# A change to a kernel

A Trainium2 kernel in raw Bass. Each change is traced through the code before it is run; then its result is given, and at the end why.

## The inputs

The reference program's inputs, by name, type and shape:

~~~text
x: float32 [4096, 128]
adj: float32 [4096, 4096]
L0_gnn_kernel: float32 [128, 128]
L0_gnn_bias: float32 [128]
L0_gnn_beta: float32 [4096]
L1_gnn_H_v: float32 [128, 1]
L2_gnn_W: float32 [128, 256]
L2_gnn_b: float32 [128]
L3_gnn_Wq: float32 [128, 128]
L3_gnn_bq: float32 [128]
L3_gnn_Wk: float32 [128, 128]
L3_gnn_bk: float32 [128]
L3_gnn_Wv: float32 [128, 128]
L3_gnn_bv: float32 [128]
L3_gnn_Ws: float32 [128, 128]
L3_gnn_bs: float32 [128]
L3_gnn_Wb: float32 [384, 1]
~~~

## The kernel

This version passes the check below. Parts that the changes do not touch are left out, as marked.

~~~python
from contextlib import ExitStack
import numpy as np
import concourse.bass as bass
from concourse import mybir
F32 = mybir.dt.float32
BF16 = mybir.dt.bfloat16
I32 = mybir.dt.int32
ALU = mybir.AluOpType
ACT = mybir.ActivationFunctionType
AX = mybir.AxisListType
P = 128
N = 4096
T = N // P
# ... lines 14 to 18 left out
H = 4
C = P // H
NC = N // P
QC = 4
# ... lines 23 to 28 stand in the diff
SCALE = float(np.float32(1.0) / np.float32(np.sqrt(C)))
def build(nc, x, adj_rows, k0, b0, beta, hv, w2, b2, wq, bq, wkvs, bkvs, wb, out, h1_table, h2_table, kv_table, adj_table):
    ctx = ExitStack()
    with ctx:
        def sb(name, shape, dt=F32):
            return ctx.enter_context(nc.sbuf_tensor(name, shape, dt))
        def sem(name):
            return ctx.enter_context(nc.semaphore(name))
        x_sb = sb("x_sb", [P, T, P])
# ... lines 38 to 42 left out
        ident = sb("ident", [P, P])
# ... lines 44 to 46 left out
        w2_sb = sb("w2_sb", [P, 2, P])
# ... lines 48 to 54 left out
        wb_bc = sb("wb_bc", [P, 3 * P])
        hv_bc = sb("hv_bc", [P, P])
        hmask = sb("hmask", [P, H])
        h_t = sb("h_t", [P, 2, P + 1])
# ... lines 59 to 61 left out
        work = sb("work", [P, 31240])
# ... lines 63 to 71 left out
        seen = sb("seen", [P, TB, T])
# ... lines 73 to 79 stand in the diff
        chunk = sb("chunk", [P, TB, T], BF16)
        more = sb("more", [P, TB, NP])
        ends4 = sb("ends4", [P, TB])
        last_end = sb("last_end", [P, 1])
# ... lines 84 to 90 stand in the diff
        qval = sb("qval", [P, 4, 3])
        qdiag = sb("qdiag", [P, 3, P])
        quad_col = sb("quad_col", [P, 3 * P], I32)
# ... lines 94 to 101 left out
        upd = work[:, 22528:23040].rearrange("p (t f) -> p t f", t=TB)
        upd2 = work[:, 23040:23552].rearrange("p (t f) -> p t f", t=TB)
        inv = work[:, 23552:23556]
# ... lines 105 to 144 stand in the diff
        link_q = sem("link_q")
# ... lines 146 to 148 left out
        bounds_ready = sem("bounds_ready")
# ... lines 150 to 152 left out
        qv_ready = sem("qv_ready")
# ... lines 154 to 162 stand in the diff
        lgT_ready = sem("lgT_ready")
        lg_done = sem("lg_done")
        mx_ready = {k: sem(f"mx_ready{k}") for k in (1, 3)}
        e_ready = {k: sem(f"e_ready{k}") for k in (1, 3)}
        al_ready = {k: sem(f"al_ready{k}") for k in (1, 3)}
# ... lines 168 to 170 left out
        pv_done = {k: sem(f"pv_done{k}") for k in (1, 2, 3)}
        pv_read = {k: sem(f"pv_read{k}") for k in (1, 2, 3)}
        w_done = sem("w_done")
# ... lines 174 to 184 left out
        z_ready = sem("z_ready")
# ... lines 186 to 201 stand in the diff
        slot_summed = [sem(f"slot_summed{q}") for q in range(NQ)]
# ... lines 203 to 220 left out
        def wait(eng, s, value):
            if isinstance(value, int) and value <= 0:
                return
            eng.wait_ge(s, value)
        def settle(eng):
            eng.nop(nofuse=True)
        def each_tile(eng, body, n=T):
            body(0, 0)
            body(1, 1)
# ... lines 230 to 240 stand in the diff
            def __init__(self, dve, s, per, turn=0):
                self.dve, self.s, self.per, self.base, self.n = dve, s, per, per * turn, 0
            def __call__(self, ins):
                self.n += 1
                assert self.n <= self.per
                ins.then_inc(self.s, 1)
                self.dve.wait_ge(self.s, self.base + self.n)
                settle(self.dve)
            def end(self):
                assert self.n == self.per, self.n
        @block.sync
        def _(sp):
            sp.dma_start(x_sb[:, :, :], x.rearrange("(t p) f -> p t f", p=P)).then_inc(ld, 16)
# ... lines 254 to 271 left out
            with sp.Fori(1, NB) as nb:
                for q in range(NQ):
                    sp.wait_ge(slot_used[q] if q < NQ - 1 else agg_done, nb)
                    sp.wait_ge(slot_summed[q], nb)
                    sp.dma_start(ring[:, q, :, :], block_rows(nb, q)).then_inc(slot_full[q], 16)
            sp.wait_ge(cst, 7)
            for table, width in ((h1_table, P + 1), (h2_table, P), (kv_table, 2 * P)):
                for lo in range(0, width, P):
                    hi = min(width, lo + P)
                    sp.dma_start(table[N:N + 1, lo:hi], zeros[0:1, 0:hi - lo]).then_inc(pads, 16)
            def store_rows(k):
# ... lines 283 to 285 left out
                with sp.Fori(0, T // 2) as i:
                    for b in range(2):
                        sp.wait_ge(ready, 2 * i + b + 1)
                        sp.dma_start(table[bass.ds((2 * i + b) * P, P), :], row[:, b, :]).then_inc(row_stored[k][b], 16)
            def adj_read(eng, k, q):
# ... lines 291 to 304 stand in the diff
            load_adj(1)
# ... lines 306 to 309 left out
            with sp.Fori(0, 4) as i:
                sp.wait_ge(state_reset[3], 8 * i + 10)
                sp.dma_start(out[bass.ds(i * (N // 4), N // 4), :].rearrange("(t p) f -> p t f", p=P),
                             x_sb[:, bass.ds(8 * i, 8), :]).then_inc(fin_out, 16)
            sp.wait_ge(fin_out, 64)
        @block.gpsimd
        def _(pool):
            for s in primed:
                pool.sem_inc(s, 1)
            nc.gpsimd.iota(iota_s[:, :, :], [[1, P], [0, T]], 0, 0, True).then_inc(iotas, 1)
            nc.gpsimd.iota(iota_c[:, :, :], [[1, NC], [0, T]], 0, 0, True).then_inc(iotas, 1)
            nc.gpsimd.iota(iota_m[:, :], [[1, T]], 0, 0, True).then_inc(iotas, 1)
            nc.gpsimd.iota(iota_p[:, :], [[1, 1]], 0, 1, True).then_inc(iotas, 1)
# ... lines 323 to 332 stand in the diff
            nc.gpsimd.memset(ident[:, :], 0.0).then_inc(cst, 1)
# ... lines 334 to 339 left out
            nc.gpsimd.affine_select(out=hmask[:, :], in_=hmask[:, :], compare_op=ALU.is_ge, fill=0.0,
                                    base=0, pattern=[[-C, H]], channel_multiplier=1).then_inc(cst, 1)
            pool.wait_ge(cst, 6)
            nc.gpsimd.affine_select(out=hmask[:, :], in_=hmask[:, :], compare_op=ALU.is_ge, fill=0.0,
                                    base=C - 1, pattern=[[C, H]], channel_multiplier=-1).then_inc(cst, 1)
            nc.gpsimd.memset(node_idx[:, T, :], N).then_inc(padded, 1)
            nc.gpsimd.memset(adj_idx[:, T, :], ZERO_ROW).then_inc(padded, 1)
# ... lines 347 to 353 stand in the diff
                    nc.gpsimd.tensor_copy(stage[:, 0, :], adj_idx[:, bass.ds(t, 1), bass.ds(QC * j, QC)]
# ... lines 355 to 357 left out
                    for c in range(QC):
                        nc.gpsimd.indirect_dma_start(
                            out=ag[:, c, :], out_offset=None, in_=adj_rows,
                            in_offset=bass.IndirectOffsetOnAxis(ap=stage[:, 0, c:c + 1], axis=0)).then_inc(ag_full, 16)
# ... lines 362 to 372 left out
            pool.wait_ge(bounds_ready, 2)
            gather_adj(T)
# ... lines 375 to 381 stand in the diff
                    pool.wait_ge(staged[k], q + 1)
                    settle(pool)
                    for c in range(QC):
# ... lines 385 to 399 stand in the diff
        @block.scalar
        def _(act):
            def normalise(k):
# ... lines 403 to 405 left out
                def relu(t, b):
                    if k in (0, 2, 3):
                        wait(act, tr_done[k], t - 1)
# ... lines 409 to 414 left out
                    nc.scalar.activation(h_t[:, b, 0:P], x_sb[:, t, :], ACT.Relu, bias=nmean[:, bass.ds(t, 1)],
                                         scale=rstd[:, bass.ds(t, 1)]).then_inc(ht_ready[k], 1)
# ... lines 417 to 420 left out
            with act.Fori(0, NB) as nb:
                act.wait_ge(agg_done, nb + 1)
# ... lines 423 to 456 stand in the diff
                    nc.scalar.activation(eT[:, c, :, :], ps[:, 5, :].rearrange("p (h n) -> p h n", h=H),
                                         ACT.Copy).then_inc(eT_out[3], 1)
                act.wait_ge(pv_done[3], q + 3)
                act.wait_ge(o_done, q + 1)
# ... lines 461 to 475 stand in the diff
                ins.then_inc(stat_done[k], 1)
            def moments(k, count):
                if count is not None:
                    dve.wait_ge(stat_done[k], count)
# ... lines 480 to 495 left out
            def node_terms(k):
                def tile(t, b):
                    dve.wait_ge(ht_ready[k], t + 1)
                    if k == 0:
# ... lines 500 to 506 stand in the diff
                    dve.wait_ge(tr_done[k], t + 1)
                    wait(dve, proj_done[k], t - 1)
                    nc.vector.tensor_copy(hT[:, b, :], ps[:, b, 0:P]).then_inc(hT_ready[k], 1)
                    dve.wait_ge(proj_done[k], t + 1)
# ... lines 511 to 563 left out
            def lists(nb, j):
# ... lines 565 to 573 left out
                link(nc.vector.scalar_tensor_tensor(idxf[:, 1, :], got[:, 0, :], float(TB), idxf[:, 1, :], ALU.mult, ALU.add))
                nc.vector.tensor_tensor(node_idx[:, n, :], idxf[:, 0, :], got[:, 1, :], ALU.add)
                nc.vector.scalar_tensor_tensor(adj_idx[:, n, :], got[:, 1, :], float(T * TB), idxf[:, 1, :], ALU.mult,
# ... lines 577 to 583 stand in the diff
                link(nc.vector.tensor_tensor(qcmp[:, :, :], ends_in, nums, ALU.is_le))
                link(nc.vector.tensor_reduce(tile, qcmp[:, :, :], AX.X, ALU.add))
# ... lines 586 to 596 left out
                for n, (v, table) in enumerate(((col, quad_col), (tile, quad_tile), (last, quad_last))):
                    if n:
                        dve.wait_ge(qv_done, n)
                    for c in range(3):
                        ins = nc.vector.tensor_scalar(qdiag[:, c, :], ident[:, :], v[:, c:c + 1], None, ALU.mult)
# ... lines 602 to 610 stand in the diff
                if q == 0:
# ... lines 612 to 651 left out
            nc.vector.memset(bounds[:, 0:1], 0.0).then_inc(bounds_ready, 1)
            dve.wait_ge(bounds_ready, 1)
# ... lines 654 to 661 left out
            lists(NB - 1, 1)
# ... lines 663 to 669 stand in the diff
            number_quads()
            old, best, total, want = sm[:, 0:1], sm[:, 1:2], sm[:, 2:3], sm[:, 3:4]
            def reset(k, turn):
                m, tot = (sm[:, 0:1], sm[:, 2:3]) if k == 1 else (sm[:, 0:4], sm[:, 8:12])
                nc.vector.memset(acc, 0.0)
                nc.vector.memset(tot, 0.0)
# ... lines 676 to 687 stand in the diff
                for c in range(QC):
# ... lines 689 to 742 stand in the diff
                dve.wait_ge(pv_read[2], q + 3)
                settle(dve)
                with dve.If(quad_value(dve, quad_last, q, 1) == 1):
                    t = quad_value(dve, quad_tile, q, T - 1)
                    link = Link(dve, link_e[2], 2, t)
                    dve.wait_ge(w_done, t + 1)
                    nc.vector.tensor_copy(aggS, acc).then_inc(agg_ready, 1)
# ... lines 750 to 772 stand in the diff
                nc.vector.tensor_tensor(qz[:, b, :, :], qT[:, bass.ds(t * P, P)].rearrange("p (a n) -> p a n", a=1)
                                        .to_broadcast([P, H, P]), hmask[:, :].rearrange("p (h a) -> p h a", a=1)
                                        .to_broadcast([P, H, P]), ALU.mult).then_inc(qz_ready, 1)
                dve.wait_ge(agT_done, q + 2)
                dve.wait_ge(s_read, H * q + 1)
                nc.vector.tensor_scalar(neg, ps[:, 1, :], 0.0, NEG, ALU.is_equal, ALU.mult).then_inc(neg_ready, 1)
                dve.wait_ge(neg_ready, q + 2)
                if not isinstance(q, int):
                    dve.wait_ge(eT_done[3], QC * q - QC + 1)
                for h in range(H):
                    dve.wait_ge(s_done, H * q + h + 2)
                    settle(dve)
# ... lines 785 to 791 stand in the diff
                link(nc.vector.tensor_tensor(best3, old3, want3[:, b, :], ALU.max))
                nc.vector.tensor_scalar(nbest[:, b, :], best3, -SCALE, None, ALU.mult)
                link(nc.vector.tensor_tensor(grown[:, b, :], old3, best3, ALU.subtract))
# ... lines 795 to 801 stand in the diff
                    dve.wait_ge(pv_done[3], q + 2)
                    nc.vector.tensor_copy(eT[:, c, :, :], ps[:, 6, :].rearrange("p (h n) -> p h n", h=H)).then_inc(eT_outd, 1)
                dve.wait_ge(al_ready[3], q + 2)
                dve.wait_ge(e_ready[3], H * q + H + 2)
                link(nc.vector.tensor_tensor(total3, total3, alpha[:, b, :], ALU.mult))
                link(nc.vector.tensor_tensor(total3, total3, part[:, b, :], ALU.add))
                heads = acc.rearrange("p (h c) -> p h c", h=H)
                link(nc.vector.tensor_tensor(heads, heads, per_head(alpha[:, b, :]), ALU.mult))
                link.end()
                dve.wait_ge(o_done, q + 2)
                nc.vector.tensor_tensor(acc, acc, ps[:, 7, P:2 * P], ALU.add).then_inc(pv_read[3], 1)
                dve.wait_ge(pv_read[3], q + 3)
                settle(dve)
            def finish3(t):
# ... lines 816 to 819 left out
                link(nc.vector.tensor_copy(fin, xr[:, t, :]))
                link(nc.vector.tensor_tensor(o.rearrange("p (c h) -> p h c", h=H), acc.rearrange("p (h c) -> p h c", h=H),
# ... lines 822 to 828 stand in the diff
                        link(ins)
                ins.then_inc(z_ready, 1)
# ... lines 831 to 855 stand in the diff
# ... lines 856 to 860 left out
                    wait(pe, hT_ready[k], t - 1)
                    nc.tensor.transpose(ps[:, b, 0:P], h_t[:, b, 0:P], ident[:, :]).then_inc(tr_done[k], 1)
                    pe.wait_ge(hT_ready[k], t + 1)
# ... lines 864 to 924 left out
            mm(ps[:, 6, 0:P], zeros[:, :], ident[:, :], start=False, stop=True).then_inc(mean_done, 1)
            for n in range(3):
                pe.wait_ge(qv_ready, n + 1)
                if n:
                    pe.wait_ge(link_q, 12 + n)
# ... lines 930 to 983 stand in the diff
                ins.then_inc(agT_done, 1)
                pe.wait_ge(kT_out, q + 2)
                pe.wait_ge(qz_ready, q + 2)
# ... lines 987 to 994 stand in the diff
                    pe.wait_ge(eT_outd if c % 2 else eT_out[3], 2 * q + c // 2 + 1)
                    for h in range(H):
                        ins = nc.tensor.transpose(ps[:, 5 + c % 2, h * P:(h + 1) * P], e[:, b, h, c * P:(c + 1) * P],
                                                  ident[:, :])
                    ins.then_inc(eT_done[3], 1)
                pe.wait_ge(pv_read[3], q + 2)
                for h in range(H):
                    for c in range(QC):
                        if h == 0:
                            pe.wait_ge(eT_outd if c % 2 else eT_out[3], 2 * q + c // 2 + 2)
                        ins = mm(ps[C * h:C * h + C, 7, 0:P], kvg[:, b, c, P + C * h:P + C * h + C], eT[:, c, h, :],
                                 start=(c == 0), stop=(c == QC - 1))
# ... lines 1007 to 1014 stand in the diff
# ... lines 1015 to 1028 left out
    out = nc.dram_tensor("out_x", (N, P), F32, kind="ExternalOutput").ap()
# ... lines 1030 to 1036 stand in the diff
    return r.results[0]["out_x"]
~~~

## The check

Each version is built for the chip and then run in the instruction-level simulator with its race detector on. The run must end, and the outputs must be finite and agree with the reference within bounds. A version can fail by a data race, a semaphore race, a deadlock, NaN or inf, wrong values, a read of memory that it has not written, or a refusal by the build. The simulator fills memory that was never written with NaN and refuses most reads of bytes that still belong to an earlier tile. The race detector takes semaphore waits and drains, with what follows from them, as order. Queue order serves between TensorE's matmuls and transposes, except in the row-tile case below; on another engine it does not order a compute instruction's write after an earlier compute instruction's read, whatever the distance. It also counts as data races, when nothing orders them, two engines on one PSUM bank and 32-partition quadrant, reads included; two matmuls from different row tiles of one tiling mode into one bank and quadrant; and two Pool instructions in which different Q7 cores both read or both write the same 16 partitions, the cores being counted from each operand's start partition. A wait on an engine's compute instruction covers its earlier compute instructions. Most reads of SBUF or PSUM bytes last written under another tensor's name are refused, padding included.

## Change 1, to the kernel above

~~~diff
--- before.py
+++ after.py
@@ -23,6 +23,9 @@
 QW = QC * P
 NP = N // QW
 QUADS = T * NP
+NBUF = 3
+STEPS = -(-QUADS // NBUF)
+BEHIND = NBUF + 1
 ZERO_ROW = NB * P * T * TB
 EPS = 1e-5
 NEG = -1e30
@@ -73,7 +76,7 @@
         flag = sb("flag", [P, TB, T], BF16)
         pos = sb("pos", [P, TB, T])
         run = sb("run", [P, TB, T])
-        stage = sb("stage", [P, 2, QC], I32)
+        stage = sb("stage", [P, NBUF, QC], I32)
         posi = sb("posi", [P, TB, T], I32)
         sloti = sb("sloti", [P, TB, T], I32)
         slot = sb("slot", [P, TB, T], BF16)
@@ -84,7 +87,9 @@
         quads = sb("quads", [P, TB])
         ends = sb("ends", [P, T + 1])
         bounds = sb("bounds", [P, T + 2], I32)
-        halves = sb("halves", [P, 2], I32)
+        step_at = sb("step_at", [P, STEPS])
+        steps = sb("steps", [P, 1])
+        stepsi = sb("stepsi", [P, 1], I32)
         qnum = sb("qnum", [P, 3])
         qnum1 = sb("qnum1", [P, 3])
         qcmp = sb("qcmp", [P, 3, T])
@@ -105,40 +110,30 @@
         ag = work[:, 30728:31240].rearrange("p (c n) -> p c n", c=QC)
         onehot = work[:, 23560:27656].bitcast(BF16).rearrange("p (b s m) -> p b s m", b=2, s=P)
         coded = work[:, 27656:30728].bitcast(BF16).rearrange("p (b v c m) -> p b v c m", b=2, v=3, c=NC)
-        ac = work[:, 0:1024].rearrange("p (b c n) -> p b c n", b=2, c=QC)
-        hg = work[:, 1024:3088].rearrange("p (b c f) -> p b c f", b=2, c=QC, f=258)
-        hg1 = work[:, 1024:2056].rearrange("p (b c f) -> p b c f", b=2, c=QC)
-        hg2 = work[:, 1024:2048].rearrange("p (b c f) -> p b c f", b=2, c=QC)
-        kvg = work[:, 1024:3072].rearrange("p (b c f) -> p b c f", b=2, c=QC)
-        neg = work[:, 3088:3600]
-        lgT = work[:, 3600:4624].rearrange("p (b c n) -> p b c n", b=2, c=QC)
-        e = work[:, 4624:8720].rearrange("p (b h m) -> p b h m", b=2, h=H)
-        eT = work[:, 8720:10768].rearrange("p (c h n) -> p c h n", c=QC, h=H)
-        kT = work[:, 10768:11280]
-        qz = work[:, 11280:12304].rearrange("p (b h n) -> p b h n", b=2, h=H)
-        acc = work[:, 12304:12432]
-        outT = work[:, 12432:12560]
-        o = work[:, 12560:12688]
-        dif = work[:, 12688:12816]
-        junk = work[:, 12816:13328]
-        fin = work[:, 13328:13456]
-        hmean = work[:, 13456:13584]
-        sm = work[:, 13584:13712]
-        aggS = work[:, 13712:13840]
-        kvrow = work[:, 13840:14352].rearrange("p (b f) -> p b f", b=2)
+        ac = work[:, 0:1536].rearrange("p (b c n) -> p b c n", b=NBUF, c=QC)
+        hg1 = work[:, 1536:3084].rearrange("p (b c f) -> p b c f", b=NBUF, c=QC)
+        hg2 = work[:, 1536:3072].rearrange("p (b c f) -> p b c f", b=NBUF, c=QC)
+        kvg = work[:, 1536:4608].rearrange("p (b c f) -> p b c f", b=NBUF, c=QC)
+        neg = work[:, 4608:5120]
+        lgT = work[:, 5120:6656].rearrange("p (b c n) -> p b c n", b=NBUF, c=QC)
+        e = work[:, 6656:12800].rearrange("p (b h m) -> p b h m", b=NBUF, h=H)
+        eT = work[:, 12800:14848].rearrange("p (c h n) -> p c h n", c=QC, h=H)
+        kT = work[:, 14848:15360]
+        acc, outT, o, dif, fin, hmean, sm, aggS = (work[:, 15360 + P * n:15360 + P * n + P] for n in range(8))
+        qz = work[:, 16384:17920].rearrange("p (b h n) -> p b h n", b=NBUF, h=H)
+        junk = work[:, 24576:24704]
+        kvrow = work[:, 24704:25216].rearrange("p (b f) -> p b f", b=2)
         qT = work[:, 20480:24576]
         xr = h_sb
         ps = ctx.enter_context(nc.psum_tensor("ps", [P, 8, 512], F32))
         ld = sem("ld")
         iotas = sem("iotas")
-        seen_done = sem("seen_done")
         flag_ready = sem("flag_ready")
         place_done = sem("place_done")
         place_read = sem("place_read")
         coded_ready = sem("coded_ready")
         list_done = sem("list_done")
         list_read = sem("list_read")
-        lists_ready = sem("lists_ready")
         link_i = sem("link_i")
         link_t = sem("link_t")
         link_l = sem("link_l")
@@ -154,9 +149,9 @@
         qv_done = sem("qv_done")
         tables_ready = sem("tables_ready")
         row_stored = {k: [sem(f"row_stored{k}_{b}") for b in range(2)] for k in (1, 2, 3)}
-        ac_full = {k: [sem(f"ac_full{k}_{b}") for b in range(2)] for k in (1, 2, 3)}
-        hg_full = {k: [sem(f"hg_full{k}_{b}") for b in range(2)] for k in (1, 2, 3)}
-        link_a = {k: sem(f"link_a{k}") for k in (1, 2, 3)}
+        ac_full = {k: [sem(f"ac_full{k}_{b}") for b in range(NBUF)] for k in (1, 2, 3)}
+        hg_full = {k: [sem(f"hg_full{k}_{b}") for b in range(NBUF)] for k in (1, 2, 3)}
+        link_a = sem("link_a")
         link_e = {k: sem(f"link_e{k}") for k in (1, 2, 3)}
         state_reset = {k: sem(f"state_reset{k}") for k in (1, 2, 3)}
         mean_done = sem("mean_done")
@@ -186,16 +181,15 @@
         ez_ready = sem("ez_ready")
         fin_out = sem("fin_out")
         cst = sem("cst")
-        chain = sem("chain")
         block = ctx.enter_context(nc.Block())
-        stat_done = [sem(f"stat_done{k}") for k in range(4)]
+        stat_done = [sem(f"stat_done{k}") for k in range(2)]
         ln_ready = [sem(f"ln_ready{k}") for k in range(4)]
         var_ready = [sem(f"var_ready{k}") for k in range(4)]
         std_ready = [sem(f"std_ready{k}") for k in range(4)]
         ht_ready = [sem(f"ht_ready{k}") for k in range(4)]
-        tr_done = [sem(f"tr_done{k}") for k in range(4)]
-        hT_ready = [sem(f"hT_ready{k}") for k in range(4)]
-        proj_done = [sem(f"proj_done{k}") for k in range(4)]
+        tr_done = {k: sem(f"tr_done{k}") for k in (0, 2, 3)}
+        hT_ready = {k: sem(f"hT_ready{k}") for k in (0, 2, 3)}
+        proj_done = {k: sem(f"proj_done{k}") for k in (0, 2, 3)}
         post_done = [sem(f"post_done{k}") for k in range(4)]
         slot_full = [sem(f"slot_full{q}") for q in range(NQ)]
         slot_used = [sem(f"slot_used{q}") for q in range(NQ)]
@@ -230,11 +224,22 @@
             with eng.Fori(1, n // 2) as i:
                 body(2 * i, 0)
                 body(2 * i + 1, 1)
-        def two_by_two(eng, body):
-            steps = eng.value_load(halves[0:1, 0:1], min_val=1, max_val=QUADS // 2)
-            with eng.Fori(0, steps) as i:
-                body(2 * i, 0)
-                body(2 * i + 1, 1)
+        class Quad:
+            def __init__(self, turn, b):
+                self.turn, self.b, self.q = turn + b // NBUF, b % NBUF, NBUF * turn + b
+            def ahead(self, n):
+                turn = self.turn + (self.b + n) // NBUF if (self.b + n) // NBUF else self.turn
+                return Quad(turn, (self.b + n) % NBUF)
+        def each_quad(eng, body):
+            last = eng.value_load(stepsi[0:1, 0:1], min_val=1, max_val=STEPS)
+            with eng.Fori(0, last) as i:
+                for b in range(NBUF):
+                    body(Quad(i, b))
+            return last
+        def adj_loaded(eng, k, g):
+            eng.wait_ge(ac_full[k][g.b], 16 * (g.turn + 1))
+        def nodes_gathered(eng, k, g):
+            eng.wait_ge(hg_full[k][g.b], 16 * QC * (g.turn + 1))
         def quad_value(eng, table, q, most):
             return eng.value_load(table[0:1, bass.ds(q, 1)], min_val=0, max_val=most)
         class Link:
@@ -291,14 +296,19 @@
                 s, n = {1: (lgT_ready, 1), 2: (pv_done[2], 2), 3: (agT_done, 1)}[k]
                 eng.wait_ge(s, q + n)
             def load_adj(k):
-                def load(q, b):
+                def load(g):
+                    q, b = g.q, g.b
                     sp.dma_start(ac[:, b, :, :], adj_table[bass.ds(q * P, P), :]
                                  .rearrange("p (c n) -> p c n", c=QC)).then_inc(ac_full[k][b], 16)
-                def step(q, b):
-                    adj_read(sp, k, q)
-                    load(q + 1, 1 - b)
-                load(0, 0)
-                two_by_two(sp, step)
+                def step(g):
+                    adj_read(sp, k, g.q)
+                    load(g.ahead(NBUF - 1))
+                for b in range(NBUF - 1):
+                    load(Quad(0, b))
+                steps = each_quad(sp, step)
+                for b in range(NBUF - 1):
+                    adj_loaded(sp, k, Quad(steps, b))
+                    settle(sp)
             store_rows(1)
             sp.wait_ge(tables_ready, 1)
             sp.wait_ge(ag_all, 1)
@@ -323,10 +333,11 @@
             nc.gpsimd.iota(iota_j[:, :, :], [[0, TB], [QW, NP]], 0, 0, True).then_inc(iotas, 1)
             nc.gpsimd.iota(row0[:, :], [[P * T * TB, NB], [1, TB]], -ZERO_ROW, 0, True).then_inc(iotas, 1)
             nc.gpsimd.iota(qnum[:, :], [[P, 3]], 0, 1, True).then_inc(iotas, 1)
+            nc.gpsimd.iota(step_at[:, :], [[NBUF, STEPS]], 0, 0, True).then_inc(iotas, 1)
             nc.gpsimd.memset(ones_b[:, :], 1.0).then_inc(iotas, 1)
             nc.gpsimd.memset(tri[:, :], 1.0).then_inc(iotas, 1)
             nc.gpsimd.memset(gate[:, :, :], 1.0).then_inc(iotas, 1)
-            pool.wait_ge(iotas, 10)
+            pool.wait_ge(iotas, 11)
             nc.gpsimd.memset(gate[:, :, 0:1], 0.0).then_inc(iotas, 1)
             nc.gpsimd.affine_select(out=tri[:, :], in_=tri[:, :], compare_op=ALU.is_gt, fill=0.0,
                                     base=0, pattern=[[1, P]], channel_multiplier=-1).then_inc(iotas, 1)
@@ -347,7 +358,7 @@
             pool.wait_ge(padded, 2)
             def gather_adj(t):
                 first = pool.value_load(bounds[0:1, bass.ds(t, 1)], min_val=0, max_val=QUADS)
-                end = pool.value_load(bounds[0:1, bass.ds(t + 1, 1)], min_val=1, max_val=QUADS + 2)
+                end = pool.value_load(bounds[0:1, bass.ds(t + 1, 1)], min_val=1, max_val=QUADS + BEHIND)
                 with pool.Fori(first, end) as q:
                     j = nc.s_assert_within(q - first, 0, NP - 1,
                                            skip_runtime_bounds_check_because="a tile has at most N neighbours")
@@ -375,7 +386,8 @@
             pool.sem_inc(ag_all, 1)
             def gather_nodes(k):
                 rows, table = {1: (hg1, h1_table), 2: (hg2, h2_table), 3: (kvg, kv_table)}[k]
-                def gather(q, b):
+                def gather(g):
+                    q, b = g.q, g.b
                     column = quad_value(pool, quad_col, q, T * NC)
                     nc.gpsimd.tensor_copy(stage[:, b, :], node_idx[:, :, :].rearrange("p t c -> p (t c)")[:, bass.ds(column, QC)]
                                           ).then_inc(staged[k], 1)
@@ -385,15 +397,19 @@
                         nc.gpsimd.indirect_dma_start(
                             out=rows[:, b, c, :], out_offset=None, in_=table,
                             in_offset=bass.IndirectOffsetOnAxis(ap=stage[:, b, c:c + 1], axis=0)).then_inc(hg_full[k][b], 16)
-                def step(q, b):
-                    pool.wait_ge(pv_done[k], q + 2)
+                def step(g):
+                    pool.wait_ge(pv_done[k], g.q + 2)
                     settle(pool)
-                    gather(q + 1, 1 - b)
+                    gather(g.ahead(NBUF - 1))
                 pool.wait_ge(tables_ready, 1)
                 for b in range(2):
                     pool.wait_ge(row_stored[k][b], 16 * (T // 2))
-                gather(0, 0)
-                two_by_two(pool, step)
+                for b in range(NBUF - 1):
+                    gather(Quad(0, b))
+                steps = each_quad(pool, step)
+                for b in range(NBUF - 1):
+                    nodes_gathered(pool, k, Quad(steps, b))
+                    settle(pool)
             pool.wait_ge(pads, 16 * 5)
             for k in (1, 2, 3):
                 gather_nodes(k)
@@ -423,34 +439,37 @@
                 act.wait_ge(up_done, 1 + nb)
                 nc.scalar.activation(aggT[:, :], ps[:, 0, :], ACT.Copy).then_inc(agg_out, 1)
             normalise(1)
-            def exps1(q, b):
+            def exps1(g):
+                q, b = g.q, g.b
                 act.wait_ge(mx_ready[1], q + 2)
                 act.wait_ge(eT_done[1], q + 1)
                 act.wait_ge(pv_read[1], q + 1)
-                nc.scalar.activation(sm[:, 10 + b:11 + b], sm[:, 6 + b:7 + b], ACT.Exp).then_inc(al_ready[1], 1)
+                nc.scalar.activation(sm[:, 12 + b:13 + b], sm[:, 4 + b:5 + b], ACT.Exp).then_inc(al_ready[1], 1)
                 nc.scalar.activation(e[:, b, 0, :], ps[:, b, :], ACT.Exp, bias=sm[:, 8 + b:9 + b],
-                                     accum_out=sm[:, 12 + b:13 + b]).then_inc(e_ready[1], 1)
+                                     accum_out=sm[:, 16 + b:17 + b]).then_inc(e_ready[1], 1)
                 act.wait_ge(eT_done[1], q + 2)
                 act.wait_ge(pv_done[1], q + 2)
-                nc.scalar.activation(eT[:, :, 0, :], ps[:, 2, :].rearrange("p (c n) -> p c n", c=QC),
+                nc.scalar.activation(eT[:, :, 0, :], ps[:, 3, :].rearrange("p (c n) -> p c n", c=QC),
                                      ACT.Copy).then_inc(eT_out[1], 1)
             use_exp()
             act.wait_ge(tables_ready, 1)
-            two_by_two(act, exps1)
+            each_quad(act, exps1)
             normalise(2)
             normalise(3)
-            def keys(q, b):
+            def keys(g):
+                q, b = g.q, g.b
                 act.wait_ge(kT_done, q + 2)
                 act.wait_ge(s_done, H * q + 1)
                 nc.scalar.activation(kT[:, :], ps[:, 0, :], ACT.Copy).then_inc(kT_out, 1)
-            def step3(q, b):
-                keys(q + 1, 1 - b)
+            def step3(g):
+                q, b = g.q, g.b
+                keys(g.ahead(1))
                 act.wait_ge(mx_ready[3], q + 2)
                 act.wait_ge(pv_read[3], q + 1)
-                nc.scalar.activation(sm[:, 28 + 4 * b:32 + 4 * b], sm[:, 12 + 4 * b:16 + 4 * b], ACT.Exp, scale=SCALE).then_inc(al_ready[3], 1)
+                nc.scalar.activation(sm[:, 36 + 4 * b:40 + 4 * b], sm[:, 12 + 4 * b:16 + 4 * b], ACT.Exp, scale=SCALE).then_inc(al_ready[3], 1)
                 for h in range(H):
-                    nc.scalar.activation(e[:, b, h, :], e[:, b, h, :], ACT.Exp, bias=sm[:, 20 + 4 * b + h:21 + 4 * b + h],
-                                         scale=SCALE, accum_out=sm[:, 36 + 4 * b + h:37 + 4 * b + h]).then_inc(e_ready[3], 1)
+                    nc.scalar.activation(e[:, b, h, :], e[:, b, h, :], ACT.Exp, bias=sm[:, 24 + 4 * b + h:25 + 4 * b + h],
+                                         scale=SCALE, accum_out=sm[:, 48 + 4 * b + h:49 + 4 * b + h]).then_inc(e_ready[3], 1)
                 for c in (0, 2):
                     act.wait_ge(eT_done[3], QC * q + c + 2)
                     act.wait_ge(pv_done[3], q + 2)
@@ -461,15 +480,15 @@
                 nc.scalar.activation(outT[:, :], ps[:, 7, 0:P], ACT.Copy).then_inc(oT_out, 1)
                 with act.If(quad_value(act, quad_last, q, 1) == 1):
                     act.wait_ge(z_ready, quad_value(act, quad_tile, q, T - 1) + 1)
-                    nc.scalar.activation(sm[:, 55:56], sm[:, 54:55], ACT.Exp, scale=-1.0).then_inc(ez_ready, 1)
+                    nc.scalar.activation(sm[:, 75:76], sm[:, 74:75], ACT.Exp, scale=-1.0).then_inc(ez_ready, 1)
             use_exp()
-            keys(0, 0)
-            two_by_two(act, step3)
+            keys(Quad(0, 0))
+            each_quad(act, step3)
         @block.vector
         def _(dve):
             dve.wait_ge(ld, 16 * NLD)
             dve.wait_ge(cst, 7)
-            dve.wait_ge(iotas, 12)
+            dve.wait_ge(iotas, 13)
             def row_stats(k, nb):
                 for j in range(TB):
                     ins = nc.vector.bn_stats(stats[:, TB * nb + j, :], x_sb[:, TB * nb + j, :])
@@ -500,7 +519,7 @@
                         nc.vector.tensor_copy(h_sb[:, t, :], h_t[:, b, 0:P]).then_inc(ht_copied, 1)
                     if k == 1:
                         wait(dve, post_done[1], t)
-                        nc.vector.tensor_tensor_reduce(out=junk[:, 0:P], in0=h_t[:, b, 0:P], in1=hv_bc[:, :], scale=1.0,
+                        nc.vector.tensor_tensor_reduce(out=junk, in0=h_t[:, b, 0:P], in1=hv_bc[:, :], scale=1.0,
                                                        scalar=0.0, op0=ALU.mult, op1=ALU.add,
                                                        accum_out=h_t[:, b, P:P + 1]).then_inc(post_done[1], 1)
                         return
@@ -577,7 +596,7 @@
                                                ALU.add).then_inc(list_read, 1)
                 link.end()
             def number_quads():
-                link = Link(dve, link_q, 16)
+                link = Link(dve, link_q, 17)
                 ends_in = ends[:, 1:T + 1].rearrange("p (a t) -> p a t", a=1).to_broadcast([P, 3, T])
                 nums = qnum[:, :].rearrange("p (c a) -> p c a", a=1).to_broadcast([P, 3, T])
                 tile, begin, col, last = (qval[:, n, :] for n in range(4))
@@ -602,9 +621,10 @@
                     ins.then_inc(qv_ready, 1)
                     dve.wait_ge(qv_done, n + 1)
                     link(nc.vector.tensor_copy(table[:, :], ps[:, 1, 0:3 * P]))
-                link(nc.vector.tensor_scalar(halves[:, 1:2], ends[:, T:T + 1], 1.0, None, ALU.add))
+                link(nc.vector.tensor_scalar(step_at[:, :], step_at[:, :], ends[:, T:T + 1], None, ALU.is_lt))
+                link(nc.vector.tensor_reduce(steps[:, :], step_at[:, :], AX.X, ALU.add))
                 link.end()
-                nc.vector.tensor_scalar(halves[:, 0:1], halves[:, 1:2], 1, None, ALU.logical_shift_right).then_inc(tables_ready, 1)
+                nc.vector.tensor_copy(stepsi[:, :], steps[:, :]).then_inc(tables_ready, 1)
                 dve.wait_ge(tables_ready, 1)
             def reduce_slot(nb, q):
                 dve.wait_ge(slot_full[q], 16 * nb + 16 if not isinstance(nb, int) else 16 * (nb + 1))
@@ -663,7 +683,7 @@
             code(NB - 1, 3)
             lists(NB - 1, 2)
             lists(NB - 1, 3)
-            nc.vector.tensor_scalar(bounds[:, T + 1:T + 2], ends[:, T:T + 1], 2.0, None, ALU.add).then_inc(bounds_ready, 1)
+            nc.vector.tensor_scalar(bounds[:, T + 1:T + 2], ends[:, T:T + 1], float(BEHIND), None, ALU.add).then_inc(bounds_ready, 1)
             dve.wait_ge(bounds_ready, 2)
             moments(1, NB)
             node_terms(1)
@@ -676,12 +696,13 @@
                 nc.vector.memset(m, -3.0e38).then_inc(state_reset[k], 1)
                 dve.wait_ge(state_reset[k], turn + 2)
                 settle(dve)
-            def logits(q, b):
-                dve.wait_ge(ac_full[1][b], 8 * (q - b) + 16)
-                dve.wait_ge(hg_full[1][b], 32 * (q - b) + 64)
+            def logits(g):
+                q, b = g.q, g.b
+                adj_loaded(dve, 1, g)
+                nodes_gathered(dve, 1, g)
                 dve.wait_ge(lgT_ready, q + 1)
                 wait(dve, lg_done, q)
-                link = Link(dve, link_a[1], 1, q)
+                link = Link(dve, link_a, 1, q)
                 link(nc.vector.tensor_scalar(neg, ac[:, b, :, :].rearrange("p c n -> p (c n)"), 0.0, NEG,
                                              ALU.is_equal, ALU.mult))
                 link.end()
@@ -689,54 +710,58 @@
                     ins = nc.vector.scalar_tensor_tensor(lgT[:, b, c, :], ac[:, b, c, :], hg1[:, b, c, P:P + 1],
                                                          neg[:, c * P:(c + 1) * P], ALU.mult, ALU.add)
                 ins.then_inc(lgT_ready, 1)
-            def maxima(q, b):
+            def maxima(g):
+                q, b = g.q, g.b
                 dve.wait_ge(lg_done, q + 2)
                 dve.wait_ge(al_ready[1], q + 1)
                 link = Link(dve, link_m[1], 3, q)
                 link(nc.vector.tensor_reduce(want, ps[:, b, :], AX.X, ALU.max))
                 link(nc.vector.tensor_tensor(best, old, want, ALU.max))
                 nc.vector.tensor_scalar(sm[:, 8 + b:9 + b], best, -1.0, None, ALU.mult)
-                link(nc.vector.tensor_tensor(sm[:, 6 + b:7 + b], old, best, ALU.subtract))
+                link(nc.vector.tensor_tensor(sm[:, 4 + b:5 + b], old, best, ALU.subtract))
                 link.end()
                 nc.vector.tensor_copy(old, best).then_inc(mx_ready[1], 1)
                 dve.wait_ge(mx_ready[1], q + 2)
-            def add_up(q, b):
+            def add_up(g):
+                q, b = g.q, g.b
                 dve.wait_ge(al_ready[1], q + 2)
                 dve.wait_ge(e_ready[1], q + 3)
-                nc.vector.scalar_tensor_tensor(total, total, sm[:, 10 + b:11 + b], sm[:, 12 + b:13 + b], ALU.mult, ALU.add)
+                nc.vector.scalar_tensor_tensor(total, total, sm[:, 12 + b:13 + b], sm[:, 16 + b:17 + b], ALU.mult, ALU.add)
                 dve.wait_ge(pv_done[1], q + 3)
-                nc.vector.scalar_tensor_tensor(acc, acc, sm[:, 10 + b:11 + b], ps[:, 4 + b, 0:P], ALU.mult,
+                nc.vector.scalar_tensor_tensor(acc, acc, sm[:, 12 + b:13 + b], ps[:, 4 + b, 0:P], ALU.mult,
                                                ALU.add).then_inc(pv_read[1], 1)
                 dve.wait_ge(pv_read[1], q + 3)
                 settle(dve)
             def finish1(t):
                 link = Link(dve, link_e[1], 7, t)
-                link(nc.vector.reciprocal(sm[:, 14:15], total))
-                link(nc.vector.tensor_scalar(sm[:, 15:16], old, 0.5 * NEG, None, ALU.is_gt))
-                link(nc.vector.tensor_tensor(sm[:, 14:15], sm[:, 14:15], sm[:, 15:16], ALU.mult))
-                link(nc.vector.tensor_scalar(sm[:, 16:17], sm[:, 15:16], -1.0, 1.0, ALU.mult, ALU.add))
-                link(nc.vector.scalar_tensor_tensor(fin, acc, sm[:, 14:15], x_sb[:, t, :], ALU.mult, ALU.add))
-                link(nc.vector.scalar_tensor_tensor(o, hmean, sm[:, 16:17], fin, ALU.mult, ALU.add))
+                link(nc.vector.reciprocal(sm[:, 20:21], total))
+                link(nc.vector.tensor_scalar(sm[:, 21:22], old, 0.5 * NEG, None, ALU.is_gt))
+                link(nc.vector.tensor_tensor(sm[:, 20:21], sm[:, 20:21], sm[:, 21:22], ALU.mult))
+                link(nc.vector.tensor_scalar(sm[:, 22:23], sm[:, 21:22], -1.0, 1.0, ALU.mult, ALU.add))
+                link(nc.vector.scalar_tensor_tensor(fin, acc, sm[:, 20:21], x_sb[:, t, :], ALU.mult, ALU.add))
+                link(nc.vector.scalar_tensor_tensor(o, hmean, sm[:, 22:23], fin, ALU.mult, ALU.add))
                 nc.vector.bn_stats(stats[:, t, :], o)
                 link(nc.vector.tensor_copy(x_sb[:, t, :], o))
                 link.end()
                 reset(1, t + 1)
-            def step1(q, b):
-                logits(q + 1, 1 - b)
-                maxima(q, b)
-                add_up(q, b)
+            def step1(g):
+                q, b = g.q, g.b
+                logits(g.ahead(1))
+                maxima(g)
+                add_up(g)
                 with dve.If(quad_value(dve, quad_last, q, 1) == 1):
                     finish1(quad_value(dve, quad_tile, q, T - 1))
             dve.wait_ge(mean_done, T + 1)
             nc.vector.tensor_scalar(hmean, ps[:, 6, 0:P], 1.0 / N, None, ALU.mult).then_inc(post_done[1], 1)
             dve.wait_ge(post_done[1], T + 1)
             reset(1, 0)
-            logits(0, 0)
-            two_by_two(dve, step1)
+            logits(Quad(0, 0))
+            each_quad(dve, step1)
             dve.wait_ge(state_reset[1], T + 2)
             moments(2, None)
             node_terms(2)
-            def step2(q, b):
+            def step2(g):
+                q, b = g.q, g.b
                 dve.wait_ge(pv_done[2], q + 3)
                 dve.wait_ge(state_reset[2], quad_value(dve, quad_tile, q, T - 1) + 2)
                 nc.vector.tensor_tensor(acc, acc, ps[:, b, 0:P], ALU.add).then_inc(pv_read[2], 1)
@@ -750,23 +775,24 @@
                     dve.wait_ge(agg_ready, t + 2)
                     nc.vector.memset(acc, 0.0).then_inc(state_reset[2], 1)
                     dve.wait_ge(w_done, t + 2)
-                    link(nc.vector.tensor_tensor(fin, ps[:, 2, 0:P], selfterm[:, t, :], ALU.add))
+                    link(nc.vector.tensor_tensor(fin, ps[:, 3, 0:P], selfterm[:, t, :], ALU.add))
                     link(nc.vector.scalar_tensor_tensor(o, fin, 0.0, x_sb[:, t, :], ALU.max, ALU.add))
                     nc.vector.bn_stats(stats[:, t, :], o)
                     link.end()
                     nc.vector.tensor_copy(x_sb[:, t, :], o).then_inc(w_read, 1)
             nc.vector.memset(acc, 0.0).then_inc(state_reset[2], 1)
-            two_by_two(dve, step2)
+            each_quad(dve, step2)
             dve.wait_ge(w_read, T + 1)
             moments(3, None)
             node_terms(3)
             old3, best3, total3 = sm[:, 0:4], sm[:, 4:8], sm[:, 8:12]
-            grown, nbest, alpha, part, want3 = (sm[:, 12 + 8 * n:20 + 8 * n].rearrange("p (b h) -> p b h", b=2)
+            grown, nbest, alpha, part, want3 = (sm[:, 12 + 12 * n:24 + 12 * n].rearrange("p (b h) -> p b h", b=NBUF)
                                                 for n in range(5))
-            z = [sm[:, 52:53], sm[:, 53:54], sm[:, 54:55]]
-            ez, nb_, some, rl = sm[:, 55:56], sm[:, 56:57], sm[:, 60:64], sm[:, 64:68]
+            z = [sm[:, 72:73], sm[:, 73:74], sm[:, 74:75]]
+            ez, nb_, some, rl = sm[:, 75:76], sm[:, 76:77], sm[:, 80:84], sm[:, 84:88]
             per_head = (lambda v: v.rearrange("p (h a) -> p h a", a=1).to_broadcast([P, H, C]))
-            def scores(q, b):
+            def scores(g):
+                q, b = g.q, g.b
                 t = 0 if isinstance(q, int) else quad_value(dve, quad_tile, q, T - 1)
                 if not isinstance(q, int):
                     dve.wait_ge(s_done, H * q - H + 1)
@@ -785,7 +811,8 @@
                     nc.vector.tensor_tensor_reduce(out=e[:, b, h, :], in0=ps[:, 2 + h % 3, :], in1=neg, scale=1.0,
                                                    scalar=-3.0e38, op0=ALU.add, op1=ALU.max,
                                                    accum_out=want3[:, b, h:h + 1]).then_inc(s_read, 1)
-            def maxima3(q, b):
+            def maxima3(g):
+                q, b = g.q, g.b
                 dve.wait_ge(s_read, H * q + H + 1)
                 dve.wait_ge(al_ready[3], q + 1)
                 link = Link(dve, link_m[3], 2, q)
@@ -795,7 +822,8 @@
                 link.end()
                 nc.vector.tensor_copy(old3, best3).then_inc(mx_ready[3], 1)
                 dve.wait_ge(mx_ready[3], q + 2)
-            def add_up3(q, b):
+            def add_up3(g):
+                q, b = g.q, g.b
                 link = Link(dve, link_u, 3, q)
                 for c in (1, 3):
                     dve.wait_ge(eT_done[3], QC * q + c + 2)
@@ -822,7 +850,7 @@
                                              per_head(rl), ALU.mult))
                 link(nc.vector.tensor_tensor(dif, o, fin, ALU.subtract))
                 for n, v in enumerate((o, fin, dif)):
-                    ins = nc.vector.tensor_tensor_reduce(out=junk[:, 0:P], in0=v, in1=wb_bc[:, n * P:(n + 1) * P],
+                    ins = nc.vector.tensor_tensor_reduce(out=junk, in0=v, in1=wb_bc[:, n * P:(n + 1) * P],
                                                          scale=1.0, scalar=z[n - 1] if n else 0.0, op0=ALU.mult,
                                                          op1=ALU.add, accum_out=z[n])
                     if n < 2:
@@ -831,25 +859,26 @@
                 dve.wait_ge(ez_ready, t + 1)
                 link(nc.vector.tensor_scalar(ez, ez, -1.0, -1.0, ALU.mult, ALU.add))
                 link(nc.vector.reciprocal(nb_, ez))
-                link(nc.vector.scalar_tensor_tensor(junk[:, 0:P], dif, nb_, o, ALU.mult, ALU.add))
-                link(nc.vector.tensor_tensor(fin, junk[:, 0:P], x_sb[:, t, :], ALU.add))
+                link(nc.vector.scalar_tensor_tensor(junk, dif, nb_, o, ALU.mult, ALU.add))
+                link(nc.vector.tensor_tensor(fin, junk, x_sb[:, t, :], ALU.add))
                 link(nc.vector.tensor_copy(x_sb[:, t, :], fin))
                 link.end()
                 reset(3, t + 1)
-            def step3(q, b):
-                maxima3(q, b)
-                scores(q + 1, 1 - b)
-                add_up3(q, b)
+            def step3(g):
+                q, b = g.q, g.b
+                maxima3(g)
+                scores(g.ahead(1))
+                add_up3(g)
                 with dve.If(quad_value(dve, quad_last, q, 1) == 1):
                     finish3(quad_value(dve, quad_tile, q, T - 1))
             reset(3, 0)
-            scores(0, 0)
-            two_by_two(dve, step3)
+            scores(Quad(0, 0))
+            each_quad(dve, step3)
         @block.tensor
         def _(pe):
             mm = nc.tensor.matmul
             pe.wait_ge(cst, 7)
-            pe.wait_ge(iotas, 12)
+            pe.wait_ge(iotas, 13)
             pe.wait_ge(ld, 16 * NLD)
             def project(k):
                 def tile(t, b):
@@ -930,54 +959,59 @@
                 mm(ps[:, 1, 0:3 * P], ones[:, :], qdiag[:, :, :].rearrange("p c n -> p (c n)"), start=True,
                    stop=True).then_inc(qv_done, 1)
             pe.wait_ge(tables_ready, 1)
-            def logits(q, b):
+            def logits(g):
+                q, b = g.q, g.b
                 pe.wait_ge(lgT_ready, q + 2)
                 pe.wait_ge(e_ready[1], q + 1)
                 for c in range(QC):
                     ins = nc.tensor.transpose(ps[:, b, c * P:(c + 1) * P], lgT[:, b, c, :], ident[:, :])
                 ins.then_inc(lg_done, 1)
-            def step1(q, b):
-                logits(q + 1, 1 - b)
+            def step1(g):
+                q, b = g.q, g.b
+                logits(g.ahead(1))
                 pe.wait_ge(e_ready[1], q + 3)
                 pe.wait_ge(eT_out[1], q + 1)
                 for c in range(QC):
-                    ins = nc.tensor.transpose(ps[:, 2, c * P:(c + 1) * P], e[:, b, 0, c * P:(c + 1) * P], ident[:, :])
+                    ins = nc.tensor.transpose(ps[:, 3, c * P:(c + 1) * P], e[:, b, 0, c * P:(c + 1) * P], ident[:, :])
                 ins.then_inc(eT_done[1], 1)
                 pe.wait_ge(eT_out[1], q + 2)
                 pe.wait_ge(pv_read[1], q + 1)
-                pe.wait_ge(hg_full[1][b], 32 * (q - b) + 64)
+                nodes_gathered(pe, 1, g)
                 for c in range(QC):
                     ins = mm(ps[:, 4 + b, 0:P], eT[:, c, 0, :], hg1[:, b, c, 0:P], start=(c == 0), stop=(c == QC - 1))
                 ins.then_inc(pv_done[1], 1)
-            logits(0, 0)
-            two_by_two(pe, step1)
+            logits(Quad(0, 0))
+            each_quad(pe, step1)
             project(2)
             pe.wait_ge(post_done[2], T)
-            def neighbours(q, b):
-                pe.wait_ge(ac_full[2][b], 8 * (q - b) + 16)
-                pe.wait_ge(hg_full[2][b], 32 * (q - b) + 64)
+            def neighbours(g):
+                q, b = g.q, g.b
+                adj_loaded(pe, 2, g)
+                nodes_gathered(pe, 2, g)
                 pe.wait_ge(pv_read[2], q + 1)
                 for c in range(QC):
                     ins = mm(ps[:, b, 0:P], hg2[:, b, c, :], ac[:, b, c, :], start=(c == 0), stop=(c == QC - 1))
                 ins.then_inc(pv_done[2], 1)
-            def step2(q, b):
-                neighbours(q + 1, 1 - b)
+            def step2(g):
+                q, b = g.q, g.b
+                neighbours(g.ahead(1))
                 with pe.If(quad_value(pe, quad_last, q, 1) == 1):
                     t = quad_value(pe, quad_tile, q, T - 1)
                     pe.wait_ge(agg_ready, t + 2)
                     pe.wait_ge(w_read, t + 1)
-                    mm(ps[:, 2, 0:P], aggS, w2_sb[:, 1, :], start=True, stop=True).then_inc(w_done, 1)
-            neighbours(0, 0)
-            two_by_two(pe, step2)
+                    mm(ps[:, 3, 0:P], aggS, w2_sb[:, 1, :], start=True, stop=True).then_inc(w_done, 1)
+            neighbours(Quad(0, 0))
+            each_quad(pe, step2)
             project(3)
             pe.wait_ge(post_done[3], T)
-            def scores(q, b):
-                pe.wait_ge(hg_full[3][b], 32 * (q - b) + 64)
+            def scores(g):
+                q, b = g.q, g.b
+                nodes_gathered(pe, 3, g)
                 pe.wait_ge(kT_out, q + 1)
                 for c in range(QC):
                     ins = nc.tensor.transpose(ps[:, 0, c * P:(c + 1) * P], kvg[:, b, c, 0:P], ident[:, :])
                 ins.then_inc(kT_done, 1)
-                pe.wait_ge(ac_full[3][b], 8 * (q - b) + 16)
+                adj_loaded(pe, 3, g)
                 pe.wait_ge(neg_ready, q + 1)
                 for c in range(QC):
                     ins = nc.tensor.transpose(ps[:, 1, c * P:(c + 1) * P], ac[:, b, c, :], ident[:, :])
@@ -987,8 +1021,9 @@
                 for h in range(H):
                     pe.wait_ge(s_read, H * q + max(h - 2, 0) + 1)
                     mm(ps[:, 2 + h % 3, :], qz[:, b, h, :], kT[:, :], start=True, stop=True).then_inc(s_done, 1)
-            def step3(q, b):
-                scores(q + 1, 1 - b)
+            def step3(g):
+                q, b = g.q, g.b
+                scores(g.ahead(1))
                 for c in range(QC):
                     if c == 0:
                         pe.wait_ge(e_ready[3], H * q + H + 2)
@@ -1007,8 +1042,8 @@
                 ins.then_inc(pv_done[3], 1)
                 pe.wait_ge(oT_out, q + 2)
                 nc.tensor.transpose(ps[:, 7, P:2 * P], outT[:, :], ident[:, :]).then_inc(o_done, 1)
-            scores(0, 0)
-            two_by_two(pe, step3)
+            scores(Quad(0, 0))
+            each_quad(pe, step3)
 def kernel(**inputs):
     import concourse.bacc as bacc
     from concourse.bass_utils import run_bass_kernel_spmd
@@ -1030,7 +1065,7 @@
     h1_table, h2_table, kv_table, adj_table = (
         nc.dram_tensor(n, shape, F32, kind="Internal").ap()
         for n, shape in (("h1_table", (N + 1, P + 1)), ("h2_table", (N + 1, P)), ("kv_table", (N + 1, 2 * P)),
-                         ("adj_table", ((QUADS + 2) * P, QW))))
+                         ("adj_table", ((QUADS + BEHIND) * P, QW))))
     build(nc, a["x"], a["adj_rows"], a["k0"], a["b0"], a["beta"], a["hv"], a["w2"], a["b2"],
           a["wq"], a["bq"], (a["wk"], a["wv"], a["ws"]), (a["bk"], a["bv"], a["bs"]), a["wb"], out, h1_table, h2_table, kv_table, adj_table)
     r = run_bass_kernel_spmd(nc, [{"in_" + n: np.ascontiguousarray(v) for n, v in arrays.items()}], core_ids=[0])
~~~

### Trace

1. The diff, in order.
- Constants: `NBUF=3`, `STEPS`, `BEHIND=4`.
- SBUF: `stage` gets three slots; `step_at`, `steps`, `stepsi` replace `halves`; the `work` views move.
- Semaphores: `ac_full` and `hg_full` get three each; several others go, and `tr_done`, `hT_ready`, `proj_done` become dicts.
- Helpers: `Quad`, `each_quad`, `adj_loaded`, `nodes_gathered`.
- SP and Pool: prefetch two ahead, with waits at the end. One more iota, so counts 11 and 13.
- ACT: new `sm` columns, PSUM bank 3.
- DVE: `junk`, `number_quads` (17 links, step count), `bounds` + 4, all step functions, `sm` columns.
- PE: banks 0-2 for logits and neighbours, 3 for transposes and w, 4-6 for pv.
- DRAM: `adj_table` has `QUADS + BEHIND` quads.

2. Step count. T=32, NP=8, so QUADS=256, STEPS=86 and `step_at` holds 0,3,...,255. `is_lt` against `ends[:, T:T + 1]`, then a sum, gives S=ceil(Q/3): Q=1 gives 1, Q=256 gives 86. The two links wait for each result. The last copy converts to int32 and raises `tables_ready`, on which every engine waits before `value_load(stepsi...)`. Links were 16 with one here, now 17 with two, and PE's `link_q` 12+n lies earlier. `step_at` is written by Pool's iota; iotas now reach 11, and gate and tri make 13. This closes.

3. Table extent. SP's last step, q=3S-1, loads 3S+1. With Q=3m+1, S=m+1 and the index is 3m+4=Q+3. `bounds[T+1]`=Q+4, so `gather_adj(T)` writes Q..Q+3. For Q=256: S=86, last index 259, and the table has 260. In the padding, j reaches 3, within NP-1. `quad_col` has 384 entries. Every loaded quad is written.

4. What do the number tables give for Q+2 and Q+3? The lines that limit `tile` and `col` are left out. `quad_value(pool, quad_col, q, T * NC)` allows 1024 at most. Whether column values stay there for the extra padding is not decided by the printed lines.

5. Is `ac` overwritten too early? load(q+2) writes slot (q+2)%3, that of q-1. Layer 1 waits `lgT_ready` q+1; DVE's logits(q) leave q+2 (PE waits for that), so q+1 means logits(q-1) are done. Layer 2: `pv_done[2]` q+2; DVE waits q+3 for quad q, so neighbours(q-1) are done. Layer 3: `agT_done` q+1, where DVE waits q+2 for q. For q=0, slot 2 is fresh in layer 1. All three suit distance two.

6. Gather slots. Pool waits `pv_done[k]` q+2, which is pv(q-1), before `gather(g.ahead(NBUF - 1))`. pv(q-1) itself followed `nodes_gathered`, so the four DMAs reading `stage[:, b, :]` have landed. `staged[k]` reaches q+1 at gather q: 1, 2 for the two first, 3 at step 0. No older index is overwritten.

7. Semaphore values. Quad 3i+b waits 16(i+1), or 64(i+1) for hg. At b=2, `ahead(1)` gives turn i+1, b=0. Could two loads on one semaphore be in flight? Load q+3 needs the reader of q finished, and that reader waited for load q. The Trainium skill's page on DMA asks for one semaphore per in-flight slot because completions fill in piecemeal; this keeps it. After the loop, slots 0 and 1 hold S+1 loads each, which SP and Pool await; slot 2 has S, awaited by a consumer.

8. Layer change. Layer 2's step 0 passes at once on the primed values and writes slot 2. Pool first waits `row_stored[2]`, fed by rows computed after layer 1's DVE loop, whose last `add_up` follows pv(3S-1). Lookahead logits(3S) also ended on DVE. SP's intervening calls are left out, but the initial load of layer 2 rests on that order as well. The extra load of 3S+1, which nobody reads, is covered by the new waits at the end.

9. Views. ac 1536; hg1 1536+1548=3084; kvg ends 4608; neg 5120; lgT 6656; e 6656+6144=12800; eT 14848; kT 15360; eight views of 128 end at 16384; qz ends 17920. Layer-internal overlap is absent. hg1 and kvg share bytes across layers only. junk 24576:24704 lies inside onehot: it is first written in `node_terms(1)`, after the last `lists` consumed PE's list results. kvrow 24704:25216 follows qT and junk. Views defined in left-out lines below 22528 cannot be compared.

10. `sm`. Layer 1: 4-6, 8-10, 12-14, 16-18, 20-22, disjoint. Layer 3: grown 12-23, nbest 24-35, alpha 36-47, part 48-59, want3 60-71, z 72-74, ez 75, nb_ 76, some 80-83, rl 84-87. ACT uses 12, 24, 36, 48 + 4b and 74/75. These agree.

11. PSUM, where the Trainium skill's page on PSUM makes any two engines on one bank and quadrant collide. Layer 1: logits(q+1) go to bank (q+1)%3 after `e_ready[1]` q+2, so exp(q-1) is done; DVE and ACT are in bank q%3. Bank 3 is written after `eT_out[1]` q+1 and read by ACT after `eT_done[1]` q+2. pv(q) goes to 4+b after `pv_read[1]` q+1, while DVE may read only q-1 in another bank. Does pv(2) in bank 6 meet the hmean read? That read has the wait `post_done[1]` T+1 before any logits. Layer 2: w in bank 3, sums in 0-2. Moving w away from bank 2 is what keeps it clear of neighbours(2). Layer 3 banks are unchanged.

12. ACT and DVE buffers. e[b] in layer 1 waits `eT_done[1]` q+1; lgT waits `lg_done` q, covering q-2 where q-3 is needed; layer 3's e and qz have older waits at distance two. Larger distance only loosens them. DVE's own rewrite of best, want and fin keeps its link waits.

13. Padding quads in steps: now up to two. Zero adjacency gives -1e30 logits against -3e38, all finite; the state is already reset and the tile outputs are written. Their `quad_last` again depends on left-out lines, used before for an odd Q.

14. Removed names. `stat_done[k]` is used with counts for 0 and 1 only (`moments(2, None)`). `tr_done` serves k 0, 2, 3, and `node_terms(1)` returns early. Semaphores fall on balance. SBUF grows by about 400 bytes a partition; the total cannot be formed.

15. Forecast: no printed line gives a fault. The riskiest new access is the load and gather of quad q+2 into slot (q-1)%3, closed by `adj_read(sp, k, g.q)` and `pool.wait_ge(pv_done[k], g.q + 2)`. The residue is the unseen limit on padding columns and unseen views. The version is expected to pass.

Verdict before the run: it passes the check (chance of passing: 77 in 100).

### Result

The version passed the check.

## Why change 1 passed

A near version failed with a data race:

~~~text
RaceCondition: Single-core race (core 0)
WRITE(stage) without proper synchronization with prior op READ(stage) that updates hg_full1_1 to 1040, but this WRITE only waited on hg_full1_1 >= 1024.
Prior Instruction I-839 :  PL DMACopy out=[dt.float32@work_set+2052:[[31240, 128], [1, 129]]] in=[dt.float32@h1_table_set:[[129, 4097], [1, 129]], dt.int32@stage_set+4:[[12, 128], [1, 1]], R[Pool_last_index_837]] queue=qPoolDynamic mode=Copy oob_is_err=True cce_op=AluOpType.bypass single_packet=False ant_dge_precooked=False  update:S[hg_full1_1]+=16
[cut]
~~~

From that version to this one:

~~~diff
--- before.py
+++ after.py
@@ -236,4 +236,5 @@
                 for b in range(NBUF):
                     body(Quad(i, b))
+            return last
         def adj_loaded(eng, k, g):
             eng.wait_ge(ac_full[k][g.b], 16 * (g.turn + 1))
@@ -305,5 +306,8 @@
                 for b in range(NBUF - 1):
                     load(Quad(0, b))
-                each_quad(sp, step)
+                steps = each_quad(sp, step)
+                for b in range(NBUF - 1):
+                    adj_loaded(sp, k, Quad(steps, b))
+                    settle(sp)
             store_rows(1)
             sp.wait_ge(tables_ready, 1)
@@ -403,5 +407,8 @@
                 for b in range(NBUF - 1):
                     gather(Quad(0, b))
-                each_quad(pool, step)
+                steps = each_quad(pool, step)
+                for b in range(NBUF - 1):
+                    nodes_gathered(pool, k, Quad(steps, b))
+                    settle(pool)
             pool.wait_ge(pads, 16 * 5)
             for k in (1, 2, 3):
~~~

The easiest place to break is the end of a layer's loop. Pool gathers two quads ahead, so after S steps the slot 1 semaphore has S+1 gathers behind it. Quad 3S is still awaited by the consumers' one-quad lookahead, but nobody consumes quad 3S+1. The next layer then begins with `gather(Quad(0, b))`, whose `tensor_copy` rewrites `stage[:, 1, :]`.

The near version called `each_quad(pool, step)` and did not wait for the outstanding gathers afterwards. Its message names the write to `stage` against the DMA reading `stage_set+4`, which is slot 1, column 0; its output at 2052 is 1536+516, slot 1 of `hg1`. The write had waited only for `hg_full1_1` >= 1024, which is 64*16, the last consumed gather of slot 1 with S=16. The unread gather's first DMA raises it to 1040, its fourth to 1088.

Here `return last` hands S to `nodes_gathered(pool, k, Quad(steps, b))`, which waits 64*(16+1)=1088 for b=1 before the next layer touches `stage`. Inside the loop, `pool.wait_ge(pv_done[k], g.q + 2)` covers reuse.

The message supplies the rule that decides: the write must be ordered after the prior DMA's completion, here by a wait that covers its count. The Trainium skill's page on DMA agrees that only the full count means the transfer has landed. The simulator pass proves nothing about the chip.

The trace in hindsight. The forecast was right. Step 7 decided it: slots 0 and 1 hold S+1 loads, slot 2 holds S, and the new waits after the loop cover the extra ones; step 8 names quad 3S+1 as the one nobody reads. Steps 4 and 13 rested on left-out lines for padding column and `quad_last` values, and step 9 left unseen `work` views open; the pass settles these for the check's input only. The closing step calls the in-loop reuse the riskiest access, while the near version broke on the tail that steps 7 and 8 had closed.

To carry over. When a prefetch distance grows past the consumers' lookahead, count the transfers issued and awaited per slot at loop exit, and check that the issuing engine waits for the unconsumed ones before the next phase rewrites their index buffer.
